# Vision-tower kernel: low-half row split for the first tiles moved to the Pool engine, with the routing, gate and tail schedule reordered on all engines

A Trainium2 kernel in raw Bass, reviewed for correctness before it was run.

## The reference

~~~python
import numpy as np
import jax
import jax.numpy as jnp
def _softmax(x, axis=-1):
    return jax.nn.softmax(x, axis=axis)
def _gelu(x):
    return jax.nn.gelu(x, approximate=True)
def _silu(x):
    return jax.nn.silu(x)
def _sigmoid(x):
    return jax.nn.sigmoid(x)
def _layernorm(x, axis=-1, eps=1e-05):
    m = jnp.mean(x, axis=axis, keepdims=True)
    v = jnp.var(x, axis=axis, keepdims=True)
    return (x - m) / jnp.sqrt(v + eps)
def _scatter_add(tgt, idx, src, axis=0):
    return tgt.at[idx].add(src)
def _segment_sum(src, seg, n):
    return jax.ops.segment_sum(src, seg, n)
kernel_name = 'mk_vit_tower_d1_tok_img768_r4_8af5f6'
def setup_inputs(seed: int=0):
    np.random.seed(seed)
    _w = jnp.asarray
    def _rec_inputs():
        import jax
        import jax.numpy as jnp
        _rk = jax.random.key(seed)
        x = -0.00016672 + 0.999947 * jax.random.normal(jax.random.fold_in(_rk, 1), (32, 3, 96, 96), jnp.float32)
        return x
    x = _rec_inputs()
    def _L0_tok_setup():
        import jax, jax.numpy as jnp
        import numpy as np
        B, C, H, W = (64, 3, 96, 96)
        P = 16
        EMBED = 192
        PATCH_DIM = C * P * P
        key = jax.random.key(seed)
        k1, k2, k3 = jax.random.split(key, 3)
        imgs = jax.random.normal(k1, (B, C, H, W), dtype=jnp.float32)
        bound = 1.0 / np.sqrt(PATCH_DIM)
        proj_w = jax.random.uniform(k2, (EMBED, PATCH_DIM), dtype=jnp.float32, minval=-bound, maxval=bound)
        proj_b = jax.random.uniform(k3, (EMBED,), dtype=jnp.float32, minval=-bound, maxval=bound)
        return {'imgs': imgs, 'proj_w': proj_w, 'proj_b': proj_b}
    _L0_tok_all = _L0_tok_setup()
    _L0_tok_in = {k: v for k, v in _L0_tok_all.items() if k in ('proj_w', 'proj_b')}
    del _L0_tok_all
    def _L0_attn_setup():
        import jax, jax.numpy as jnp
        import numpy as np
        QUAT = 4
        QMAX = float(2 ** QUAT - 1)
        HEADS = 12
        DIM_HEAD = 64
        def ste_round(x):
            return x + jax.lax.stop_gradient(jnp.round(x) - x)
        def fake_quant(q, s, z):
            zr = ste_round(z)
            return s * (jnp.clip(ste_round(q / s) + zr, 0.0, QMAX) - zr)
        key = jax.random.key(seed)
        k0, k1, k2, k3 = jax.random.split(key, 4)
        B, N, dim = (4, 512, 192)
        inner = HEADS * DIM_HEAD
        x = jax.random.normal(k0, (B, N, dim), jnp.float32)
        ww1 = jax.random.normal(k1, (3 * inner, dim), jnp.float32) * 0.02
        ww2 = jax.random.normal(k2, (dim, inner), jnp.float32) * 0.02
        bb2 = jax.random.normal(k3, (dim,), jnp.float32) * 0.02
        f = jnp.float32
        return {'x': x, 'ww1': ww1, 'ww2': ww2, 'bb2': bb2, 'sx1': f(0.27), 'zx1': f(8.0), 'sw1': f(0.0107), 'zw1': f(8.0), 'sq': f(0.15), 'zq': f(8.0), 'sk': f(0.15), 'zk': f(8.0), 'sa': f(1.0 / 15.0), 'za': f(0.0), 'sv': f(0.15), 'zv': f(8.0), 'sx2': f(0.05), 'zx2': f(8.0), 'sw2': f(0.0107), 'zw2': f(8.0)}
    _L0_attn_all = _L0_attn_setup()
    _L0_attn_in = {k: v for k, v in _L0_attn_all.items() if k in ('ww1', 'ww2', 'bb2', 'sx1', 'zx1', 'sw1', 'zw1', 'sq', 'zq', 'sk', 'zk', 'sa', 'za', 'sv', 'zv', 'sx2', 'zx2', 'sw2', 'zw2')}
    del _L0_attn_all
    def _L0_ffn_setup():
        import jax, jax.numpy as jnp
        import numpy as np
        B, T, E = (2, 256, 192)
        H = 768
        N_EXP = 4
        key = jax.random.key(seed)
        ks = jax.random.split(key, 8)
        s_e = 1.0 / np.sqrt(E)
        s_h = 1.0 / np.sqrt(H)
        return {'x': jax.random.normal(ks[0], (B, T, E), dtype=jnp.float32), 'Wg': jax.random.uniform(ks[1], (E, N_EXP), minval=-s_e, maxval=s_e, dtype=jnp.float32), 'bg': jax.random.uniform(ks[2], (N_EXP,), minval=-s_e, maxval=s_e, dtype=jnp.float32), 'W1': jax.random.uniform(ks[3], (N_EXP, E, H), minval=-s_e, maxval=s_e, dtype=jnp.float32), 'b1': jax.random.uniform(ks[4], (N_EXP, H), minval=-s_e, maxval=s_e, dtype=jnp.float32), 'W2': jax.random.uniform(ks[5], (N_EXP, H, E), minval=-s_h, maxval=s_h, dtype=jnp.float32), 'b2': jax.random.uniform(ks[6], (N_EXP, E), minval=-s_h, maxval=s_h, dtype=jnp.float32)}
    _L0_ffn_all = _L0_ffn_setup()
    _L0_ffn_in = {k: v for k, v in _L0_ffn_all.items() if k in ('Wg', 'bg', 'W1', 'b1', 'W2', 'b2')}
    del _L0_ffn_all
    return {'x': x, 'L0_tok_proj_w': _L0_tok_in['proj_w'], 'L0_tok_proj_b': _L0_tok_in['proj_b'], 'L0_attn_ww1': _L0_attn_in['ww1'], 'L0_attn_ww2': _L0_attn_in['ww2'], 'L0_attn_bb2': _L0_attn_in['bb2'], 'L0_attn_sx1': _L0_attn_in['sx1'], 'L0_attn_zx1': _L0_attn_in['zx1'], 'L0_attn_sw1': _L0_attn_in['sw1'], 'L0_attn_zw1': _L0_attn_in['zw1'], 'L0_attn_sq': _L0_attn_in['sq'], 'L0_attn_zq': _L0_attn_in['zq'], 'L0_attn_sk': _L0_attn_in['sk'], 'L0_attn_zk': _L0_attn_in['zk'], 'L0_attn_sa': _L0_attn_in['sa'], 'L0_attn_za': _L0_attn_in['za'], 'L0_attn_sv': _L0_attn_in['sv'], 'L0_attn_zv': _L0_attn_in['zv'], 'L0_attn_sx2': _L0_attn_in['sx2'], 'L0_attn_zx2': _L0_attn_in['zx2'], 'L0_attn_sw2': _L0_attn_in['sw2'], 'L0_attn_zw2': _L0_attn_in['zw2'], 'L0_ffn_Wg': _L0_ffn_in['Wg'], 'L0_ffn_bg': _L0_ffn_in['bg'], 'L0_ffn_W1': _L0_ffn_in['W1'], 'L0_ffn_b1': _L0_ffn_in['b1'], 'L0_ffn_W2': _L0_ffn_in['W2'], 'L0_ffn_b2': _L0_ffn_in['b2']}
def reference(x, L0_tok_proj_w, L0_tok_proj_b, L0_attn_ww1, L0_attn_ww2, L0_attn_bb2, L0_attn_sx1, L0_attn_zx1, L0_attn_sw1, L0_attn_zw1, L0_attn_sq, L0_attn_zq, L0_attn_sk, L0_attn_zk, L0_attn_sa, L0_attn_za, L0_attn_sv, L0_attn_zv, L0_attn_sx2, L0_attn_zx2, L0_attn_sw2, L0_attn_zw2, L0_ffn_Wg, L0_ffn_bg, L0_ffn_W1, L0_ffn_b1, L0_ffn_W2, L0_ffn_b2):
    import jax
    import jax.numpy as jnp
    def _L0_tok_ref(imgs, proj_w, proj_b):
        import jax, jax.numpy as jnp
        import numpy as np
        B, C, H, W = (64, 3, 96, 96)
        P = 16
        EMBED = 192
        PATCH_DIM = C * P * P
        b, c, h, w = imgs.shape
        p = P
        x = imgs.reshape(b, c, h // p, p, w // p, p)
        x = x.transpose(0, 2, 4, 1, 3, 5)
        x = x.reshape(b, h // p * (w // p), c * p * p)
        return jnp.einsum('bnd,ed->bne', x, proj_w) + proj_b
    def _L0_attn_ref(x, ww1, ww2, bb2, sx1, zx1, sw1, zw1, sq, zq, sk, zk, sa, za, sv, zv, sx2, zx2, sw2, zw2):
        import jax, jax.numpy as jnp
        import numpy as np
        QUAT = 4
        QMAX = float(2 ** QUAT - 1)
        HEADS = 12
        DIM_HEAD = 64
        def ste_round(x):
            return x + jax.lax.stop_gradient(jnp.round(x) - x)
        def fake_quant(q, s, z):
            zr = ste_round(z)
            return s * (jnp.clip(ste_round(q / s) + zr, 0.0, QMAX) - zr)
        B, N, dim = x.shape
        scale = DIM_HEAD ** (-0.5)
        qkv = fake_quant(x, sx1, zx1) @ fake_quant(ww1, sw1, zw1).T
        q, k, v = jnp.split(qkv, 3, axis=-1)
        def split_heads(t):
            return t.reshape(B, N, HEADS, DIM_HEAD).transpose(0, 2, 1, 3)
        q, k, v = map(split_heads, (q, k, v))
        dots = jnp.einsum('bhnd,bhmd->bhnm', fake_quant(q, sq, zq), fake_quant(k, sk, zk)) * scale
        a = jax.nn.softmax(dots, axis=-1)
        out = jnp.einsum('bhnm,bhmd->bhnd', fake_quant(a, sa, za), fake_quant(v, sv, zv))
        out = out.transpose(0, 2, 1, 3).reshape(B, N, HEADS * DIM_HEAD)
        return fake_quant(out, sx2, zx2) @ fake_quant(ww2, sw2, zw2).T + bb2
    def _L0_ffn_ref(x, Wg, bg, W1, b1, W2, b2):
        import jax, jax.numpy as jnp
        import numpy as np
        B, T, E = (2, 256, 192)
        H = 768
        N_EXP = 4
        gate_logits = jnp.einsum('bte,en->btn', x, Wg) + bg
        top = jnp.argmax(gate_logits, axis=-1)
        h = jax.nn.gelu(jnp.einsum('bte,neh->nbth', x, W1) + b1[:, None, None, :], approximate=False)
        y = jnp.einsum('nbth,nhe->nbte', h, W2) + b2[:, None, None, :]
        onehot = jax.nn.one_hot(top, N_EXP, dtype=x.dtype)
        out = jnp.einsum('nbte,btn->bte', y, onehot)
        return out
    h = _L0_tok_ref(x, L0_tok_proj_w, L0_tok_proj_b)
    h = h + _L0_attn_ref(_layernorm(h, axis=-1), L0_attn_ww1, L0_attn_ww2, L0_attn_bb2, L0_attn_sx1, L0_attn_zx1, L0_attn_sw1, L0_attn_zw1, L0_attn_sq, L0_attn_zq, L0_attn_sk, L0_attn_zk, L0_attn_sa, L0_attn_za, L0_attn_sv, L0_attn_zv, L0_attn_sx2, L0_attn_zx2, L0_attn_sw2, L0_attn_zw2)
    h = h + _L0_ffn_ref(_layernorm(h, axis=-1), L0_ffn_Wg, L0_ffn_bg, L0_ffn_W1, L0_ffn_b1, L0_ffn_W2, L0_ffn_b2)
    return h
_drawn_inputs = setup_inputs
def setup_inputs(seed=0):
    import zlib
    import numpy as np
    out = dict(_drawn_inputs(seed))
    spreads = {}
    factors = {}
    for name, (base, spread) in spreads.items():
        noise = np.random.default_rng([zlib.crc32(name.encode()), seed]).standard_normal(out[name].shape)
        drawn = base * np.exp(spread * noise) if base else spread * noise
        out[name] = jnp.asarray(drawn.astype(out[name].dtype))
    for name, factor in factors.items():
        out[name] = (out[name] * factor).astype(out[name].dtype)
    return out
~~~

## The kernel before

This version passed the check below.

Parts that the change does not touch are left out, as marked.

~~~python
from contextlib import ExitStack
import concourse.bass as bass
from concourse import mybir
F32 = mybir.dt.float32
BF16 = mybir.dt.bfloat16
F16 = mybir.dt.float16
I16 = mybir.dt.int16
I32 = mybir.dt.int32
U32 = mybir.dt.uint32
ALU = mybir.AluOpType
ACT = mybir.ActivationFunctionType
AX = mybir.AxisListType
P = 128
ROUND = 1.5 * 2.0 ** 23
QMAX = 15.0
EPS = 1e-5
WSCALE = 64.0
YB = 4
NCONST = 3 + 4 + 3 + 4 + 12 + 1 + 12 + 4 + 1
X1, W1Q, QQ, KQ, AQ, VQ, X2, W2Q = range(8)
def vit_kernel(nc, patches_d, proj_w_d, proj_b_d, quant_d, ww1_d, ww2_d, bb2_d,
               gate_w_d, gate_b_d, w1_d, b1_d, w2_d, b2_d, out_d):
    _, TT, KE, _ = patches_d.shape
    T = TT * P
    E = proj_w_d.shape[2]
    EC = E // 2
    TAIL = E - P
    NTOK = 36
    IMGS = T // NTOK
    PAIRS = IMGS // 2
    HEADS, DH = 12, 64
    INNER = HEADS * DH
    HB = INNER // P
    _, NEXP, HM = b1_d.shape
    HID = HM * P
    CH = 288
    CI = CH // NTOK
    CHUNKS = T // CH
    PPC = PAIRS // CHUNKS
    HT = HEADS * NTOK
    TRI = 3
    TR = TRI * NTOK
    TRIS = HEADS // TRI
    G3 = HEADS // (2 * TRI)
    SG = 2 * TRIS
    SLOT_TILES = (T + NEXP * (P - 1)) // P
    SLOTS = (NEXP - 1) * T + SLOT_TILES * P
    BLANKS = 3
    CENTRE_AT, GATES_AT = 5, 12
    KEEP_FROM, KEEP_TO = 2, 12
    WAVES = [(0, 4), (4, 7), (7, TT)]
    IDX = 2 * E + TAIL
    ROW = IDX + 4
    HI, LO = 2 * E, 2 * E + 2 * P
    QG, VG = HB // 2, PPC
    with ExitStack() as ctx:
        def sb(name, shape, dt=F32):
            return ctx.enter_context(nc.sbuf_tensor(name, shape, dt))
        def sem(name):
            return ctx.enter_context(nc.semaphore(name))
        def psum(name, shape):
            return ctx.enter_context(nc.psum_tensor(name, shape, F32))
        lin_bank = [psum(f"lin_bank{i}", [P, 2, 512]) for i in range(2)]
        score_bank = psum("score_bank", [P, 512])
        probT_bank = psum("probT_bank", [P, 512])
        head_bank = psum("head_bank", [P, 2, 512])
        proj_bank = [score_bank[:, SG * NTOK:SG * NTOK + E]] * (TT - 4) + [lin_bank[0][:, 0, 0:E], lin_bank[1][:, 0, 0:E], score_bank[:, 0:E], head_bank[:, 1, 0:E]]
        rowT_bank = [probT_bank[:, 256:512]] * 4 + [lin_bank[1][:, 0, 0:256], probT_bank[:, 256:512], head_bank[:, 0, 0:256], probT_bank[:, 256:512], lin_bank[0][:, 0, 0:256]]
# ... lines 69 to 112 left out
        QROW = G3 * CI * 4 * TR
# ... lines 114 to 118 left out
        VB = 2 * PPC - 1
# ... lines 120 to 169 left out
        FREE_TILES = len(homes)
# ... lines 171 to 182 left out
        slots_d = nc.dram_tensor("slots", (SLOTS, ROW), F32).ap()
# ... lines 184 to 187 left out
        stored = [sem(f"stored{b}") for b in range(YB)]
        w1_in = [sem(f"w1_in{e}") for e in range(NEXP)]
        w2_in = [sem(f"w2_in{e}") for e in range(NEXP)]
        patch_in = [sem(f"patch_in{t}") for t in range(TT)]
        ww1_in = [sem(f"ww1_in{s}") for s in range(3)]
        xs_in = [sem(f"xs_in{j}") for j in range(SLOT_TILES)]
        pool_step, nought_ok, ident_ok, pad_ok, qpad_ok, blank_ok, const_ok, setup, scales_ok, psum_clear = map(sem, (
            "pool_step", "nought_ok", "ident_ok", "pad_ok", "qpad_ok", "blank_ok", "const_ok", "setup", "scales_ok", "psum_clear"))
        w_int, w_quant, emb_ps, h_ok, stat_ok, aggr_ok, var_ok, rstd_ok, rscale_ok, norm_ok, xq_ok = map(sem, (
            "w_int", "w_quant", "emb_ps", "h_ok", "stat_ok", "aggr_ok", "var_ok", "rstd_ok", "rscale_ok",
            "norm_ok", "xq_ok"))
        hb_ok, xqT_ps, xqT_ok = map(sem, ("hb_ok", "xqT_ps", "xqT_ok"))
        lin_ps, lin_int, q_ok, k_ok, v_ok = map(sem, ("lin_ps", "lin_int", "q_ok", "k_ok", "v_ok"))
        s_ps, mx_ok, dif_ok, ex_ok, den_ok, rden_ok, aint_ok, aq_ok = map(sem, (
            "s_ps", "mx_ok", "dif_ok", "ex_ok", "den_ok", "rden_ok", "aint_ok", "aq_ok"))
        aT_ps, aT_ok, o_ps, o_int, o_ok = map(sem, ("aT_ps", "aT_ok", "o_ps", "o_int", "o_ok"))
        pr_ps, h2_ok, xn_ok, xhi_ok, xlo_ok, rowT_ps, rowT_ok, gate_ps = map(sem, (
            "pr_ps", "h2_ok", "xn_ok", "xhi_ok", "xlo_ok", "rowT_ps", "rowT_ok", "gate_ps"))
        centre_ps, gate_c_ok, scaled_ok = map(sem, ("centre_ps", "gate_c_ok", "scaled_ok"))
        whi_ok, wlo_ok, route, onehot_ok, count_ps, logit_ok, slot_ok, slot_row_ok, expert_ok = map(sem, (
            "whi_ok", "wlo_ok", "route", "onehot_ok", "count_ps", "logit_ok", "slot_ok", "slot_row_ok", "expert_ok"))
        slotT_ps, slotT_ok, up_ps, g_ok, ghi_ok, glo_ok, down_ps, res_ok, y_ok = map(sem, (
            "slotT_ps", "slotT_ok", "up_ps", "g_ok", "ghi_ok", "glo_ok", "down_ps", "res_ok", "y_ok"))
        STEPS = PAIRS - 1
        def lin_groups(i):
            if i == -1:
                return [("q", 0, n) for n in range(QG)] + [("k", 0, n) for n in range(QG)]
            if i == -0.5:
                return [("v", 0, n) for n in range(VG - 2)]
            out = []
            c, r = divmod(i, PPC)
            if i < 2:
                out.append(("v", 0, VG - 2 + i))
            if c + 1 < CHUNKS:
                if r == 0:
                    out += [("q", c + 1, n) for n in range(QG)]
                if r == 1:
# ... lines 225 to 227 left out
            return out
        def tiles_at(i, delay):
            return [t for t in range(TT) if i - delay == 4 + min(2 * t, PAIRS - 2)]
        lin_no, lin_order = {}, []
# ... lines 232 to 235 left out
        SPLITS = [(1, e, c) for e in range(NEXP) for c in range(2)] + [(2, e, c) for e in range(NEXP) for c in range(2)]
        EARLY = 2 * NEXP
        IN_STEPS = EARLY // 2
# ... lines 239 to 246 left out
        WCH = [(s, c) for s in range(3) for c in range(2)] + [(3, c) for c in range(2)]
# ... lines 248 to 263 left out
        def _(sp):
# ... lines 265 to 286 left out
            for b in range(BLANKS):
                sp.dma_start(slots_d[b * tiles * P:(b + 1) * tiles * P, :].rearrange("(j p) n -> p j n", p=P),
                             blank[:].unsqueeze(1).to_broadcast([P, tiles, ROW])).then_inc(blank_out, 16)
            for e in range(NEXP):
                if e == 0:
                    sp.wait_ge(emb_ps, TT)
                if e == 1:
                    sp.wait_ge(w_int, len(WCH))
                if e >= 2:
                    sp.wait_ge(wlo_ok, 2 * e - 2)
# ... lines 297 to 307 left out
        def _(pool):
            gp = nc.gpsimd
            steps = [0]
            def step(ins):
                steps[0] += 1
                ins.then_inc(pool_step, 1)
                pool.wait_ge(pool_step, steps[0])
            gp.memset(nought[:], 0.0).then_inc(nought_ok, 1)
            step(gp.memset(ident[:], 0.0))
            step(gp.affine_select(out=ident[:], in_=ident[:], compare_op=ALU.not_equal, fill=1.0, base=0,
                                  pattern=[[-1, P]], channel_multiplier=1))
            gp.tensor_copy(identb[:], ident[:]).then_inc(ident_ok, 1)
            gp.tensor_copy(identh[:], ident[:]).then_inc(ident_ok, 1)
            gp.memset(nhalf[:], -0.5).then_inc(ident_ok, 1)
            pool.wait_ge(ident_ok, 3)
            step(gp.memset(blank[:, 0:IDX], 0.0))
            gp.iota(blank[:, IDX:ROW].bitcast(I32), pattern=[[0, 4]], base=T, channel_multiplier=1).then_inc(blank_ok, 1)
            gp.iota(row[:, :, IDX:ROW].bitcast(I32), pattern=[[P, TT], [0, 4]], base=0,
                    channel_multiplier=1).then_inc(blank_ok, 1)
            gp.memset(row[:, :, IDX - TAIL // 2:IDX], 0.0).then_inc(const_ok, 1)
            step(gp.memset(before[:], 1.0))
            gp.affine_select(out=before[:], in_=before[:], compare_op=ALU.is_gt, fill=0.0, base=0,
                             pattern=[[1, P]], channel_multiplier=-1).then_inc(const_ok, 1)
            gp.memset(ones[:], 1.0).then_inc(const_ok, 1)
            gp.memset(averager[:], 1.0 / E).then_inc(const_ok, 1)
            gp.memset(onehot[:, TT], 0.0).then_inc(const_ok, 1)
            for e in range(NEXP):
                gp.memset(prio[:, e:e + 1], float(NEXP - e)).then_inc(const_ok, 1)
                if e:
                    gp.memset(earlier[:, e, 0:e], 1.0).then_inc(const_ok, 1)
                gp.memset(earlier[:, e, e:], 0.0).then_inc(const_ok, 1)
            for j in range(SLOT_TILES):
                gp.memset(tile_no[:, j:j + 1], float(j)).then_inc(const_ok, 1)
                gp.memset(tile_row[:, j:j + 1], float(j * P - T)).then_inc(const_ok, 1)
            for e in range(NEXP):
                gp.memset(region[:, e:e + 1], float(e * TT)).then_inc(const_ok, 1)
            def add_bias(t):
                if t == 0:
                    pool.wait_ge(bb2_in, 16)
                pool.wait_ge(norm_ok, t + 1)
                gp.tensor_tensor(row[:, t, 0:E], row[:, t, 0:E], bb2[:], ALU.add).then_inc(hb_ok, 1)
            for t in range(TT):
                pool.wait_ge(var_ok, t + 1)
                gp.tensor_tensor(rstd[:, t:t + 1], veps[:, t:t + 1], nhalf[:], ALU.pow).then_inc(rstd_ok, 1)
                if t >= 1:
                    add_bias(t - 1)
            add_bias(TT - 1)
            def scale(t):
                pool.wait_ge(var_ok, TT + t + 1)
                gp.tensor_tensor(rstd[:, t:t + 1], veps[:, t:t + 1], nhalf[:], ALU.pow).then_inc(rstd_ok, 1)
            def scatter(w, t0, t1):
                if w == 0:
                    pool.wait_ge(blank_out, 16 * BLANKS)
                    pool.wait_ge(const_ok, NCONST)
                pool.wait_ge(xlo_ok, t1)
                pool.wait_ge(xhi_ok, 2 * t1)
                pool.wait_ge(slot_ok, w + 1)
                for t in range(t0, t1):
                    gp.indirect_dma_start(out=slots_d, out_offset=bass.IndirectOffsetOnAxis(ap=slot[:, t:t + 1], axis=0),
                                          in_=row[:, t, :], in_offset=None,
                                          bounds_check=SLOTS - 1, oob_is_err=False).then_inc(scattered, 16)
            for t in range(5):
                scale(t)
            scatter(0, 0, 2)
            scale(5)
            scale(6)
            scatter(0, 2, 4)
            pool.wait_ge(var_ok, 2 * TT)
            gp.tensor_tensor(rstd[:, 7:TT], veps[:, 7:TT], nhalf[:].to_broadcast([P, 2]), ALU.pow).then_inc(rstd_ok, 2)
            scatter(1, 4, 7)
            scatter(2, 7, TT)
            for j in range(SLOT_TILES):
                pool.wait_ge(y_ok, j + 1)
                gp.indirect_dma_start(out=out_d, out_offset=bass.IndirectOffsetOnAxis(
                                          ap=xs(j)[:, IDX:IDX + 1].bitcast(I32), axis=0),
                                      in_=yo[:, j % YB, :], in_offset=None,
                                      bounds_check=T - 1, oob_is_err=False).then_inc(stored[j % YB], 16)
            for b in range(YB):
                pool.wait_ge(stored[b], 16 * (SLOT_TILES // YB))
        @block.scalar
        def _(act):
            a = nc.scalar
            def weights(n):
                s, w, wi, _ = weight_views(n)
                if WCH[n][0] < 3:
                    act.wait_ge(ww1_in[WCH[n][0]], 16)
                if 2 <= n < 6:
                    act.wait_ge(w_quant, n - 1)
                a.activation(wi, w, ACT.Copy, scale=inv[0:w.shape[0], s:s + 1]).then_inc(w_int, 1)
            def tokens_T(c):
                act.wait_ge(xqT_ps, c + 1)
# ... lines 399 to 401 left out
            def linear(x):
# ... lines 403 to 406 left out
                if kind == "v":
                    p = c * PPC + n
                    if p == 0:
                        act.wait_ge(w_quant, 6)
                    if p >= 2:
                        act.wait_ge(v_ok, p - 1)
                    a.activation(vint[:, p % 2].rearrange("p (s n) -> p s n", s=2), bank[:, :, 0:INNER // 2],
                                 ACT.Copy, scale=rv).then_inc(lin_int, 1)
                    return
                if c >= 1 and n == 0:
                    act.wait_ge(q_ok if kind == "q" else k_ok, 2 * c if kind == "q" else c)
                if kind == "k":
                    a.activation(kint[:, 2 * n:2 * n + 2], bank[:, :, 0:CH], ACT.Copy, scale=rk).then_inc(lin_int, 1)
                    return
                a.activation(qint[:, :, :, n], bank[:, :, 0:CH].rearrange(
                                 "p g (i n) -> p g i n", n=NTOK), ACT.Copy, scale=rq).then_inc(lin_int, 1)
            def split_high(n):
                if n < EARLY:
# ... lines 425 to 427 left out
                w, whi, _ = split_views(n)
                a.activation(whi, w, ACT.Copy, scale=WSCALE).then_inc(whi_ok, 1)
            def exponential(p):
                act.wait_ge(dif_ok, p + 1)
                if p >= 2:
                    act.wait_ge(aint_ok, p - 1)
                a.activation(ex[0:TR, p % 2], dif[0:TR, p % 2], ACT.Exp, scale=cexp[0:TR]).then_inc(ex_ok, 1)
            def output(p):
                act.wait_ge(o_ps, p + 1)
                if p == 0:
                    act.wait_ge(w_quant, len(WCH))
                if p >= 4 and p % 2 == 0:
                    act.wait_ge(o_ok, p // 2 - 1)
                dst = oint[:, p // 2 % 2, :, (p % 2) * 2 * NTOK:(p % 2 + 1) * 2 * NTOK]
                a.activation(dst.rearrange("p m (r n) -> p r m n", r=2),
                             head_bank[:, :, 0:HB * NTOK].rearrange("p r (m n) -> p r m n", m=HB),
                             ACT.Copy, scale=ro).then_inc(o_int, 1)
            def norm_high(t):
                act.wait_ge(xn_ok, t + 1)
                a.copy(row16[:, t, HI:HI + E], xn[:, t % 2]).then_inc(xhi_ok, 1)
                a.copy(row16[:, t, HI + E:HI + 2 * P], xn[:, t % 2, P:E]).then_inc(xhi_ok, 1)
            def probs_T(p):
                act.wait_ge(aT_ps, p + 1)
                if p >= 2:
                    act.wait_ge(o_ps, p - 1)
                a.copy(aT[:, p % 2], probT_bank[:, 0:HT // 2].bitcast(BF16)).then_inc(aT_ok, 1)
            def row_T(t):
                act.wait_ge(rowT_ps, t + 1)
                if t >= 3:
# ... lines 457 to 459 left out
            blocks = q[:].rearrange("p b n -> p (b n)").bitcast(F32)
            a.copy(blocks, nought[:].to_broadcast([P, blocks.shape[1]])).then_inc(qpad_ok, 1)
            pads = xqT[:].rearrange("p c i n -> p (c i n)").bitcast(F32)
            a.copy(pads, nought[0:EC].to_broadcast([EC, pads.shape[1]])).then_inc(pad_ok, 1)
            act.wait_ge(scales_ok, 1)
            act.wait_ge(pad_ok, 1)
# ... lines 466 to 487 left out
                if i >= 2:
                    output(i - 2)
                for x in lin_groups(i)[1:]:
                    linear(x)
                for t in tiles_at(i, 3):
                    norm_high(t)
                if i >= 1:
                    probs_T(i - 1)
                for t in tiles_at(i, 2):
                    row_T(t)
                for n in splits_at(i):
                    split_high(n)
            exponential(15)
            output(13)
            probs_T(14)
            norm_high(4)
            output(14)
            probs_T(15)
            output(15)
            row_T(5)
            row_T(6)
            split_high(12)
            norm_high(5)
            norm_high(6)
            split_high(13)
            split_high(14)
            row_T(7)
            row_T(8)
            norm_high(7)
            norm_high(8)
            split_high(15)
            act.wait_ge(const_ok, 1)
            a.activation(warm[:], nhalf[0:1], ACT.Gelu)
            act.wait_ge(b12_in, 32)
            act.wait_ge(expert_ok, 1)
            experts = load_experts(mybir.EngineType.Activation)
            def slots_T(j):
                act.wait_ge(slotT_ps, j + 1)
# ... lines 526 to 542 left out
        def _(dve):
# ... lines 544 to 571 left out
            def weights(n):
                s, w, wi, wq = weight_views(n)
                dve.wait_ge(w_int, n + 1)
                clip(wq, wi, s, w.shape[0]).then_inc(w_quant, 1)
            def moments(t, n):
                d.bn_stats(stats[:, n % 2], row[:, t, 0:E]).then_inc(stat_ok, 1)
# ... lines 578 to 580 left out
            def guard(t, n):
                dve.wait_ge(aggr_ok, n + 1)
                d.tensor_scalar(veps[:, t:t + 1], mv[:, t, 1:2], EPS, None, ALU.add).then_inc(var_ok, 1)
            def token_scale(t):
                dve.wait_ge(rstd_ok, t + 1)
                d.tensor_tensor(rscale[:, t:t + 1], rstd[:, t:t + 1], inv[:, X1:X1 + 1], ALU.mult).then_inc(rscale_ok, 1)
            def round_tokens(t):
                dve.wait_ge(rscale_ok, t + 1)
                d.tensor_scalar(xint[:, t % 2], row[:, t, 0:E], mv[:, t, 0:1], rscale[:, t:t + 1],
                                ALU.subtract, ALU.mult).then_inc(norm_ok, 1)
            def clip_tokens(t):
                dve.wait_ge(norm_ok, t + 1)
# ... lines 593 to 673 left out
            def centre_gate():
                dve.wait_ge(gate_in, 32)
                dve.wait_ge(centre_ps, 1)
                d.tensor_tensor(gate_c[:], gate_w[:], centre_bank.unsqueeze(1).to_broadcast([EC, 2, NEXP]),
                                ALU.subtract).then_inc(gate_c_ok, 1)
            def scaled(w):
                ts, n = wave(w)
                dve.wait_ge(gate_ps, ts.stop)
                dve.wait_ge(rstd_ok, TT + ts.stop)
                d.tensor_tensor(logit[:, ts], gate_bank[:, ts], each_expert(rstd[:, ts], n), ALU.mult).then_inc(scaled_ok, 1)
            def biased(w):
                ts, n = wave(w)
                if w == 0:
                    dve.wait_ge(gate_in, 32)
                    dve.wait_ge(const_ok, NCONST)
                dve.wait_ge(scaled_ok, w + 1)
                d.tensor_tensor(logit[:, ts], logit[:, ts], each_tile(gate_b[:], n), ALU.add).then_inc(logit_ok, 1)
            def best_of(w):
                ts, n = wave(w)
                dve.wait_ge(logit_ok, w + 1)
# ... lines 694 to 706 left out
            def picked(w):
                ts, n = wave(w)
                dve.wait_ge(route, done["best_rank", w])
                d.tensor_tensor(onehot[:, ts], logit[:, ts], each_expert(best[:, ts], n), ALU.is_equal).then_inc(onehot_ok, 1)
            def placed(w):
                ts, n = wave(w)
                dve.wait_ge(onehot_ok, w + 1)
                dve.wait_ge(count_ps, w + 1)
                routing(d.tensor_tensor(place[:, ts], count_bank[:, ts], onehot[:, ts], ALU.mult), "placed", w)
            def summed(w):
                ts, n = wave(w)
                dve.wait_ge(route, done["placed", w])
                routing(d.tensor_reduce(slot_f[:, ts], place[:, ts], AX.X, ALU.add), "summed", w)
            def slotted(w):
                ts, n = wave(w)
                dve.wait_ge(route, done["summed", w])
                d.tensor_copy(slot[:, ts], slot_f[:, ts]).then_inc(slot_ok, 1)
            def row_sum(p):
                dve.wait_ge(ex_ok, p + 1)
                d.tensor_reduce(den[0:TR, p % 2], groups(ex[0:TR, p % 2]), AX.X, ALU.add).then_inc(den_ok, 1)
# ... lines 727 to 735 left out
                dve.wait_ge(aint_ok, p + 1)
                if p >= 2:
                    dve.wait_ge(aT_ps, p - 1)
                clip(aq[0:TR, p % 2], aint[0:TR, p % 2], AQ, TR).then_inc(aq_ok, 1)
            def clip_outputs(n):
                dve.wait_ge(o_int, 2 * n + 2)
                clip(oT[:, :, n * 4 * NTOK:(n + 1) * 4 * NTOK], oint[:, n % 2], X2).then_inc(o_ok, 1)
            def project(t):
                dve.wait_ge(pr_ps, t + 1)
                dve.wait_ge(hb_ok, t + 1)
                d.scalar_tensor_tensor(row[:, t, 0:E], proj_bank[t], so, row[:, t, 0:E],
                                       ALU.mult, ALU.add).then_inc(h2_ok, 1)
            def row_moments(t):
                dve.wait_ge(h2_ok, t + 1)
                moments(t, TT + t)
            def norm(t):
                dve.wait_ge(rstd_ok, TT + t + 1)
                if t >= 2:
                    dve.wait_ge(xlo_ok, t - 1)
                d.tensor_scalar(xn[:, t % 2], row[:, t, 0:E], mv[:, t, 0:1], rstd[:, t:t + 1],
                                ALU.subtract, ALU.mult).then_inc(xn_ok, 1)
            def norm_low(t):
                dve.wait_ge(xhi_ok, 2 * t + 2)
                d.tensor_tensor(row16[:, t, LO:LO + E], xn[:, t % 2], row16[:, t, HI:HI + E],
                                ALU.subtract).then_inc(xlo_ok, 1)
            for i in range(STEPS):
                new, old = i >= 1, i >= 1
                p = i - 1
                for t in tiles_at(i, 1):
                    dve.wait_ge(pr_ps, t + 1)
                if new:
                    row_max(i)
                if i == CENTRE_AT + 1:
                    centre_gate()
                if i == STEPS - 1:
                    scaled(0)
                if old:
                    row_sum(p)
                if i == STEPS - 1:
                    biased(0)
                if new:
                    less_max(i)
                if i == STEPS - 1:
                    best_of(0)
                if i == 1:
                    token_scale(TT - 1)
                    round_tokens(TT - 1)
                    clip_tokens(TT - 1)
                    for n in range(TT - 2, len(WCH)):
                        weights(n)
                for t in tiles_at(i, 1):
                    project(t)
                clipped = clips_of(i - 1) if i else []
                values = [x for x in clipped if x[0] == "v"]
                if old:
                    inverse(p)
                if i >= 4 and i % 2 == 0:
                    clip_outputs(i // 2 - 2)
                for x in values[:1]:
                    linear(x)
                for t in tiles_at(i, 1):
                    row_moments(t)
                if i == STEPS - 1:
                    marked(0)
                if old:
                    product(p)
                for x in values[1:]:
                    linear(x)
                if i == STEPS - 1:
                    ranked(0)
                for t in tiles_at(i, 2):
                    norm(t)
                if i == STEPS - 1:
                    best_rank(0)
                    clip_probs(p)
                    picked(0)
                for t in tiles_at(i, 4):
                    norm_low(t)
                if old and i < STEPS - 1:
                    clip_probs(p)
                for t in tiles_at(i, 1):
                    variance(t, TT + t)
                for x in clipped:
                    if x[0] != "v":
                        linear(x)
                for t in tiles_at(i, 1):
                    guard(t, TT + t)
                if i < STEPS - 1:
                    for n in splits_at(i - 1):
                        if n < IN_STEPS:
                            split_low(n)
            row_max(15)
            row_sum(14)
            less_max(15)
            inverse(14)
            product(14)
            clip_probs(14)
            row_sum(15)
            placed(0)
            inverse(15)
            summed(0)
            product(15)
            slotted(0)
            clip_probs(15)
            clip_outputs(6)
            norm_low(4)
            project(5)
            row_moments(5)
            variance(5, TT + 5)
            guard(5, TT + 5)
            project(6)
            row_moments(6)
            variance(6, TT + 6)
            guard(6, TT + 6)
            clip_outputs(7)
            norm(5)
            norm(6)
            norm_low(5)
            scaled(1)
            biased(1)
            best_of(1)
            marked(1)
            ranked(1)
            project(7)
            best_rank(1)
            row_moments(7)
            picked(1)
            norm_low(6)
            project(8)
            variance(7, TT + 7)
            row_moments(8)
            placed(1)
            variance(8, TT + 8)
            summed(1)
            dve.wait_ge(aggr_ok, 2 * TT)
            d.tensor_scalar(veps[:, 7:TT], mv[:, 7:TT, 1], EPS, None, ALU.add).then_inc(var_ok, 2)
            slotted(1)
            norm(7)
            norm(8)
            scaled(2)
            biased(2)
            best_of(2)
            marked(2)
            norm_low(7)
            ranked(2)
            best_rank(2)
            norm_low(8)
            picked(2)
            placed(2)
            summed(2)
            slotted(2)
            rstep(d.tensor_scalar(ntile[:], count_bank[:, TT], 1.0 / P, (P - 1) / 2 / P, ALU.mult, ALU.add))
            rstep(d.tensor_tensor(prod[:], earlier[:], each_tile(ntile[:], NEXP), ALU.mult))
            rstep(d.tensor_reduce(first[:], prod[:], AX.X, ALU.add))
            rstep(d.tensor_tensor(started[:], each_expert(tile_no[:], SLOT_TILES), each_tile(first[:], SLOT_TILES),
                                  ALU.is_ge))
            rstep(d.tensor_reduce(expert_f[:], started[:], AX.X, ALU.add))
            rstep(d.tensor_tensor(start_of[:], started[:], each_tile(first[:], SLOT_TILES), ALU.mult))
            rstep(d.tensor_reduce(first_of[:], start_of[:], AX.X, ALU.max))
# ... lines 895 to 918 left out
            def g_low(j, half):
                ms = slice(half * HM // 2, (half + 1) * HM // 2)
                dve.wait_ge(ghi_ok, 2 * j + half + 1)
                d.tensor_tensor(gs[:, j % 2, 1, ms], g[:, j % 2, ms], gs[:, j % 2, 0, ms],
                                ALU.subtract).then_inc(glo_ok, 1)
            for j in range(SLOT_TILES):
                g_high(j, 0)
# ... lines 926 to 935 left out
        def _(pe):
            mm = nc.tensor.matmul
            def embed(t):
                pe.wait_ge(patch_in[t], 16)
                if t >= 3:
                    pe.wait_ge(h_ok, t - 2 if t < TT - 1 else t - 1)
                for kc in range(KE):
                    last = mm(emb_bank[t][:, 0:E], patches[:, t, kc], proj_w[:, kc], start=kc == 0, stop=kc == KE - 1)
                last.then_inc(emb_ps, 1)
            def tokens_T(c):
# ... lines 946 to 952 left out
                last.then_inc(xqT_ps, 1)
            def linear(x, keep=False):
                kind, c, n = x
                j = lin_no[x]
# ... lines 957 to 961 left out
                if n == 0:
                    pe.wait_ge(xqT_ok, c + 1)
                    pe.wait_ge(w_quant, {"q": 2, "k": 4, "v": 6}[kind])
                for half in range(2):
                    for kc in range(2):
# ... lines 967 to 1025 left out
            def project(t):
# ... lines 1027 to 1031 left out
                pe.wait_ge(o_ok, -(-(t + 1) * P // (4 * NTOK)))
                pe.wait_ge(w_quant, len(WCH))
                for m in range(HB):
                    last = mm(proj_bank[t], oT[:, m, t * P:(t + 1) * P], ww2q[:, m], start=m == 0,
                              stop=m == HB - 1)
                last.then_inc(pr_ps, 1)
            def row_T(t):
                if 1 <= t < TT - 1 and t != 6:
                    pe.wait_ge(rowT_ok, t)
# ... lines 1041 to 1047 left out
            def centre_gate():
                pe.wait_ge(gate_in, 32)
                pe.wait_ge(const_ok, NCONST)
                for c in range(2):
                    last = mm(centre_bank, averager[:], gate_w[:, c], start=c == 0, stop=c == 1)
                last.then_inc(centre_ps, 1)
            def gate(t):
                pe.wait_ge(rowT_ok, t + 1)
                pe.wait_ge(gate_c_ok, 1)
                pe.wait_ge(lin_int, len(lin_order))
                for w, (t0, t1) in enumerate(WAVES):
                    if w and t0 <= t < t1:
# ... lines 1060 to 1063 left out
                last.then_inc(gate_ps, 1)
            def count(w):
                t0, t1 = WAVES[w]
                end = t1 + (t1 == TT)
                pe.wait_ge(onehot_ok, w + 1)
                pe.wait_ge(const_ok, NCONST)
                pe.wait_ge(lin_int, len(lin_order))
                if w:
                    pe.wait_ge(slot_ok, w)
# ... lines 1073 to 1077 left out
                mm(bank[:, t0:t1], ones[:],
                   region[:].unsqueeze(1).to_broadcast([P, t1 - t0, NEXP]), start=False, stop=True).then_inc(count_ps, 1)
            def keep(bank, n):
                for x in range(n):
                    mm(bank, ones[:], ww2q[:].rearrange("p m n -> p (m n)")[:, 0:512], start=True, stop=True)
# ... lines 1083 to 1100 left out
            for i in range(STEPS):
                pe.wait_ge(dif_ok, i + 1)
                for t in tiles_at(i, 1):
                    pe.wait_ge(h2_ok, t + 1)
                if i == CENTRE_AT:
                    centre_gate()
                scores(i + 1)
                if i == KEEP_FROM:
                    pe.wait_ge(w_quant, len(WCH))
                    pe.wait_ge(const_ok, NCONST)
                for x in lin_groups(i)[:1]:
                    linear(x, KEEP_FROM <= i < KEEP_TO)
                if 2 <= i < CHUNKS:
                    pe.wait_ge(aT_ok, i - 1)
                    tokens_T(i)
                if i >= KEEP_TO:
                    pe.wait_ge(lin_int, len(lin_order))
                    keep(lin_bank[0][:, 0], 3)
                for t in tiles_at(i, 0):
                    if i < STEPS - 1:
                        project(t)
                if i >= 2:
                    attend(i - 2)
                if i >= KEEP_TO:
                    keep(lin_bank[0][:, 0], 3)
                for x in lin_groups(i)[1:]:
                    linear(x, KEEP_FROM <= i < KEEP_TO)
                if i == GATES_AT:
                    for t in range((GATES_AT - 6) // 2):
                        gate(t)
                for t in tiles_at(i, 2):
                    pe.wait_ge(aT_ok, i - 1)
                    row_T(t)
                if i >= 1:
                    probs_T(i - 1)
                if i > GATES_AT:
                    for t in tiles_at(i, 3):
                        gate(t)
            attend(13)
            count(0)
            pe.wait_ge(dif_ok, PAIRS)
            keep(score_bank[:], 2)
            probs_T(14)
            project(5)
            attend(14)
            probs_T(15)
            pe.wait_ge(rowT_ok, 5)
            project(6)
            keep(score_bank[:], 1)
            attend(15)
            keep(score_bank[:], 2)
            row_T(5)
            gate(4)
            row_T(6)
            gate(5)
            gate(6)
            project(7)
            project(8)
            pe.wait_ge(h2_ok, 6)
            keep(lin_bank[0][:, 0], 2)
            count(1)
            row_T(7)
            row_T(8)
            gate(7)
            gate(8)
            count(2)
            def pieces(x):
                return [x[:, HI:HI + P], x[:, LO:LO + P], x[:, HI + P:HI + 2 * P], x[:, LO + P:LO + 2 * P]]
            def slots_T(j):
                pe.wait_ge(xs_in[j], 16)
                if j >= 2:
                    pe.wait_ge(slotT_ok, j - 1)
                out = slotT_bank[j % 2][:, 0:2 * P].bitcast(F16).rearrange("p (s n) -> p s n", s=4)
# ... lines 1174 to 1176 left out
            PASSES = [(0, 0), (0, 1), (1, 0), (2, 2), (2, 3)]
# ... lines 1178 to 1222 left out
            for j in range(SLOT_TILES):
                pe.wait_ge(slotT_ok, j + 1)
                if j == 1:
                    pe.wait_ge(wlo_ok, len(SPLITS))
                for m in range(HM):
                    up(j, m)
# ... lines 1229 to 1240 left out
_OUT = ((32, 36, 192), "float32")
def kernel(**inputs):
# ... lines 1243 to 1277 left out
    for name, arr in arrays.items():
        sent[f"in_{name}"] = np.ascontiguousarray(arr)
        args.append(nc.dram_tensor(f"in_{name}", arr.shape, mybir.dt.from_np(arr.dtype), kind="ExternalInput").ap())
    args.append(nc.dram_tensor("out_0", (tok, emb), F32, kind="ExternalOutput").ap())
# ... lines 1282 to 1285 left out
~~~

## The change

The change takes load off the Vector engine near the end of attention. Pool computes the fp16 low half of the normalised rows for the first four tiles, counted by a new semaphore `pool_lo_ok`, and Vector keeps the other five on `xlo_ok`. Wave-0 routing (`scaled`, `best_of`, `placed`, `summed`, `slotted`) is interleaved with the last softmax steps so that slots are known sooner and the first scatter can take three tiles. On TensorE, `count(0)`, `gate(3)`, `gate(4)` and `row_T(5)` move earlier, and idle time at step 1 is filled with warm-up matmuls.

~~~diff
--- before.py
+++ after.py
@@ -46,8 +46,9 @@
     SLOT_TILES = (T + NEXP * (P - 1)) // P
     SLOTS = (NEXP - 1) * T + SLOT_TILES * P
     BLANKS = 3
     CENTRE_AT, GATES_AT = 5, 12
+    POOL_LOWS = 4
     KEEP_FROM, KEEP_TO = 2, 12
     WAVES = [(0, 4), (4, 7), (7, TT)]
     IDX = 2 * E + TAIL
     ROW = IDX + 4
@@ -202,8 +203,9 @@
             "s_ps", "mx_ok", "dif_ok", "ex_ok", "den_ok", "rden_ok", "aint_ok", "aq_ok"))
         aT_ps, aT_ok, o_ps, o_int, o_ok = map(sem, ("aT_ps", "aT_ok", "o_ps", "o_int", "o_ok"))
         pr_ps, h2_ok, xn_ok, xhi_ok, xlo_ok, rowT_ps, rowT_ok, gate_ps = map(sem, (
             "pr_ps", "h2_ok", "xn_ok", "xhi_ok", "xlo_ok", "rowT_ps", "rowT_ok", "gate_ps"))
+        pool_lo_ok = sem("pool_lo_ok")
         centre_ps, gate_c_ok, scaled_ok = map(sem, ("centre_ps", "gate_c_ok", "scaled_ok"))
         whi_ok, wlo_ok, route, onehot_ok, count_ps, logit_ok, slot_ok, slot_row_ok, expert_ok = map(sem, (
             "whi_ok", "wlo_ok", "route", "onehot_ok", "count_ps", "logit_ok", "slot_ok", "slot_row_ok", "expert_ok"))
         slotT_ps, slotT_ok, up_ps, g_ok, ghi_ok, glo_ok, down_ps, res_ok, y_ok = map(sem, (
@@ -358,21 +360,30 @@
             def scatter(w, t0, t1):
                 if w == 0:
                     pool.wait_ge(blank_out, 16 * BLANKS)
                     pool.wait_ge(const_ok, NCONST)
-                pool.wait_ge(xlo_ok, t1)
+                if t1 > POOL_LOWS:
+                    pool.wait_ge(xlo_ok, t1 - POOL_LOWS)
+                else:
+                    pool.wait_ge(pool_lo_ok, t1)
                 pool.wait_ge(xhi_ok, 2 * t1)
                 pool.wait_ge(slot_ok, w + 1)
                 for t in range(t0, t1):
                     gp.indirect_dma_start(out=slots_d, out_offset=bass.IndirectOffsetOnAxis(ap=slot[:, t:t + 1], axis=0),
                                           in_=row[:, t, :], in_offset=None,
                                           bounds_check=SLOTS - 1, oob_is_err=False).then_inc(scattered, 16)
+            def norm_low(t):
+                pool.wait_ge(xhi_ok, 2 * t + 2)
+                gp.tensor_tensor(row16[:, t, LO:LO + E], xn[:, t % 2], row16[:, t, HI:HI + E],
+                                 ALU.subtract).then_inc(pool_lo_ok, 1)
             for t in range(5):
                 scale(t)
-            scatter(0, 0, 2)
-            scale(5)
-            scale(6)
-            scatter(0, 2, 4)
+                if t:
+                    norm_low(t - 1)
+            scatter(0, 0, 3)
+            pool.wait_ge(var_ok, TT + 7)
+            gp.tensor_tensor(rstd[:, 5:7], veps[:, 5:7], nhalf[:].to_broadcast([P, 2]), ALU.pow).then_inc(rstd_ok, 2)
+            scatter(0, 3, 4)
             pool.wait_ge(var_ok, 2 * TT)
             gp.tensor_tensor(rstd[:, 7:TT], veps[:, 7:TT], nhalf[:].to_broadcast([P, 2]), ALU.pow).then_inc(rstd_ok, 2)
             scatter(1, 4, 7)
             scatter(2, 7, TT)
@@ -502,10 +513,10 @@
             probs_T(14)
             norm_high(4)
             output(14)
             probs_T(15)
+            row_T(5)
             output(15)
-            row_T(5)
             row_T(6)
             split_high(12)
             norm_high(5)
             norm_high(6)
@@ -750,9 +761,12 @@
                 moments(t, TT + t)
             def norm(t):
                 dve.wait_ge(rstd_ok, TT + t + 1)
                 if t >= 2:
-                    dve.wait_ge(xlo_ok, t - 1)
+                    if t - 2 < POOL_LOWS:
+                        dve.wait_ge(pool_lo_ok, t - 1)
+                    else:
+                        dve.wait_ge(xlo_ok, t - 1 - POOL_LOWS)
                 d.tensor_scalar(xn[:, t % 2], row[:, t, 0:E], mv[:, t, 0:1], rstd[:, t:t + 1],
                                 ALU.subtract, ALU.mult).then_inc(xn_ok, 1)
             def norm_low(t):
                 dve.wait_ge(xhi_ok, 2 * t + 2)
@@ -766,18 +780,16 @@
                 if new:
                     row_max(i)
                 if i == CENTRE_AT + 1:
                     centre_gate()
-                if i == STEPS - 1:
-                    scaled(0)
-                if old:
+                if old and i < STEPS - 1:
                     row_sum(p)
-                if i == STEPS - 1:
-                    biased(0)
                 if new:
                     less_max(i)
                 if i == STEPS - 1:
-                    best_of(0)
+                    scaled(0)
+                    row_sum(p)
+                    biased(0)
                 if i == 1:
                     token_scale(TT - 1)
                     round_tokens(TT - 1)
                     clip_tokens(TT - 1)
@@ -788,8 +800,10 @@
                 clipped = clips_of(i - 1) if i else []
                 values = [x for x in clipped if x[0] == "v"]
                 if old:
                     inverse(p)
+                if i == STEPS - 1:
+                    best_of(0)
                 if i >= 4 and i % 2 == 0:
                     clip_outputs(i // 2 - 2)
                 for x in values[:1]:
                     linear(x)
@@ -808,10 +822,8 @@
                 if i == STEPS - 1:
                     best_rank(0)
                     clip_probs(p)
                     picked(0)
-                for t in tiles_at(i, 4):
-                    norm_low(t)
                 if old and i < STEPS - 1:
                     clip_probs(p)
                 for t in tiles_at(i, 1):
                     variance(t, TT + t)
@@ -824,19 +836,19 @@
                     for n in splits_at(i - 1):
                         if n < IN_STEPS:
                             split_low(n)
             row_max(15)
+            less_max(15)
+            placed(0)
             row_sum(14)
-            less_max(15)
+            summed(0)
             inverse(14)
+            slotted(0)
             product(14)
             clip_probs(14)
             row_sum(15)
-            placed(0)
             inverse(15)
-            summed(0)
             product(15)
-            slotted(0)
             clip_probs(15)
             clip_outputs(6)
             norm_low(4)
             project(5)
@@ -848,20 +860,19 @@
             variance(6, TT + 6)
             guard(6, TT + 6)
             clip_outputs(7)
             norm(5)
+            scaled(1)
             norm(6)
-            norm_low(5)
-            scaled(1)
             biased(1)
             best_of(1)
             marked(1)
+            norm_low(5)
             ranked(1)
             project(7)
             best_rank(1)
             row_moments(7)
             picked(1)
-            norm_low(6)
             project(8)
             variance(7, TT + 7)
             row_moments(8)
             placed(1)
@@ -869,12 +880,13 @@
             summed(1)
             dve.wait_ge(aggr_ok, 2 * TT)
             d.tensor_scalar(veps[:, 7:TT], mv[:, 7:TT, 1], EPS, None, ALU.add).then_inc(var_ok, 2)
             slotted(1)
+            norm_low(6)
+            scaled(2)
             norm(7)
+            biased(2)
             norm(8)
-            scaled(2)
-            biased(2)
             best_of(2)
             marked(2)
             norm_low(7)
             ranked(2)
@@ -1118,8 +1130,11 @@
                     keep(lin_bank[0][:, 0], 3)
                 for t in tiles_at(i, 0):
                     if i < STEPS - 1:
                         project(t)
+                if i > GATES_AT:
+                    for t in tiles_at(i, 3):
+                        gate(t)
                 if i >= 2:
                     attend(i - 2)
                 if i >= KEEP_TO:
                     keep(lin_bank[0][:, 0], 3)
@@ -1132,28 +1147,28 @@
                     pe.wait_ge(aT_ok, i - 1)
                     row_T(t)
                 if i >= 1:
                     probs_T(i - 1)
-                if i > GATES_AT:
-                    for t in tiles_at(i, 3):
-                        gate(t)
+                if i == 1:
+                    pe.wait_ge(w_quant, len(WCH))
+                    pe.wait_ge(const_ok, NCONST)
+                    keep(head_bank[:, 0], 5)
+            count(0)
             attend(13)
-            count(0)
             pe.wait_ge(dif_ok, PAIRS)
             keep(score_bank[:], 2)
             probs_T(14)
             project(5)
             attend(14)
             probs_T(15)
             pe.wait_ge(rowT_ok, 5)
+            gate(4)
             project(6)
-            keep(score_bank[:], 1)
+            row_T(5)
             attend(15)
             keep(score_bank[:], 2)
-            row_T(5)
-            gate(4)
+            gate(5)
             row_T(6)
-            gate(5)
             gate(6)
             project(7)
             project(8)
             pe.wait_ge(h2_ok, 6)
~~~

## The check

The check is the build for the chip, then a run in the instruction-level simulator with its race detector on. The run must end, and the outputs must be finite and agree with the reference within bounds. The ways it can end:

A. it passes
B. a data race: two accesses to the same memory (SBUF, PSUM or DRAM) that nothing orders, a PSUM bank conflict among them
C. a semaphore race: a wait that different increments can meet, or an increment or clear that is not ordered with a wait and can change what the wait sees
D. deadlock or hang: instructions wait on each other for ever, whether the build finds the cycle, the simulator stops, or the run times out
E. NaN or inf turns up in an output or on the way
F. wrong values: finite, but they differ from the reference by more than the check allows
G. a read of memory that was never written or still holds another tile's data, or an access out of bounds
H. the build refuses the kernel: no space, an operand or instruction that the hardware rules do not allow, or a check of the builder such as low-precision accumulation
I. the chip stops the program with an error

## The review, before the run

Sizes: T=1152, TT=9, PAIRS=16, STEPS=15. `tiles_at(i, d)` puts tile t at i = 4+2t+d.

**Split low halves.** Pool runs scale(0), scale(1), low(0), …, scale(4), low(3), so `pool_lo_ok` ends at 4. Vector runs tiles 4 to 8, so `xlo_ok` ends at 5.
- `norm(t)` for t=2..5 waits `pool_lo_ok` 1..4. For t=6..8 it waits `xlo_ok` 1..3. Each is exactly the reader of tile t-2 in the same `xn` buffer.
- Scatter waits are `pool_lo_ok` 3, then 4, then `xlo_ok` 3 and 5. All are right.
- Pool reads `xn` after `xhi_ok`, which ACT raises after `xn_ok`. This is safe.
- A hidden wait on the old `xlo_ok` total would hang. None is visible.

**Scales.** `rstd_ok` counts 9+5+2+2=18, and `var_ok` reaches 16 before the paired pow on columns 5:7. `norm(5)` needs 15 and gets 16. Pool reaches that pow after `slot_ok` 1, which Vector raises well before `guard(5)`. There is no cycle.

**Wave-0 routing.** `placed(0)` waits for `count(0)`. That needs only `picked(0)` and PE step 14, both before it. `less_max(14)` and `less_max(15)` now precede `row_sum`. Their `dif` buffers were last read by exponentials 12 and 13, already covered by `row_sum(12)` and `row_sum(13)`. This is safe.

**Warm-up in `head_bank` at i==1.** `attend(0)` first writes it at i=2 on the same engine. `w_quant` 8 comes from Vector before `clip_probs(0)`, which `probs_T(0)` has already required, so the wait cannot deadlock. Embedding reads on Vector precede it.

**Vector tail.** `scaled(2)` before `norm(7)` needs gates 7 and 8. Those need ACT `row_T(7)` and `row_T(8)`, which follow `norm_high(6)`; `norm(6)` is already issued. There is no cycle.

**Transposes in the TensorE tail.** This place deserves the least trust. `rowT_bank[5]` is `probT_bank[:, 256:512]`. ACT's `probs_T` reads `probT_bank[:, 0:HT // 2]`, columns 0 to 215 of the same one-bank tensor.
- The old order was `probs_T(15)`, …, `attend(15)`, …, `row_T(5)`. `attend(15)` consumes `aT` and so must wait for `aT_ok` 16, meaning ACT's copy has finished.
- The new order is `probs_T(15)`, `pe.wait_ge(rowT_ok, 5)`, `gate(4)`, `project(6)`, `row_T(5)`, `attend(15)`. The implied wait now comes after the transpose.

The replacement waits do not cover it:
- `rowT_ok` 5 is ACT's step-14 copy.
- `project(6)` needs `o_ok` 7, from `clip_outputs(6)`, which waits only `o_int` 14.
- A wait on `h2_ok` 6, if `row_T` has one, reaches ACT no further than through `norm_low(4)` and `xhi_ok` 10.
- ACT issues `norm_high(4)` before `output(14)` and `probs_T(15)`, so none of these proves the copy is done.

The loop guards the same hazard at its call site: `pe.wait_ge(aT_ok, i - 1)` then `row_T(t)`. The tail call has no such line. The columns are disjoint, so no value is overwritten. But the Trainium skill's page "PSUM — Partial Sum Buffer" says a TensorE write and a ScalarE read in one bank and quadrant collide even at disjoint columns. The kernel orders its other shared banks this way too: `dve.wait_ge(pr_ps, t + 1)` comes before `row_max`.

An `aT_ok` wait inside the unseen lines of PE `row_T` would close this. The old code did not need one.

**Other tail points.** `row_T(6)` reuses `head_bank[:, 0]` after `output(15)`. The old order also needed a hidden wait there, so it should still hold. ACT's `row_T(5)` before `output(15)` matches PE's new order and creates no cycle.

**Numerics.** The arithmetic is the same subtraction into fp16, on another engine. Warm-up results are overwritten before any read.

Chances: A 0.36, B 0.52, C 0.02, D 0.05, E 0.01, F 0.01, G 0.01, H 0.02, I 0.00.

Forecast: B.

## The result

The version failed with a data race.

~~~text
PsumBankConflict: PSUM bank conflict (core 0): PE WRITE(probT_bank) and the earlier Activation READ(probT_bank) both use PSUM bank 5, partitions 0-31, and nothing orders them: the earlier instruction is Activation instruction #128 and engine PE is only synchronized with Activation instructions through #126. Two engines may not access one 2048-byte PSUM bank within the same 32-partition quadrant at the same time, reads included and whether or not their bytes overlap (here partitions 0-127 on Activation and 0-95 on PE): the bank is one single-ported RAM per partition and the hardware does not arbitrate. On trn2 the NEFF runs to completion and NRT reports TRAINIUM_NC_ERROR_TYPE_PSUM_COLLISION (NRT_EXEC_COMPLETED_WITH_ERR, code 1004), a colliding read can return corrupted data and a colliding Activation or DVE write is mostly dropped; measured for every pairing of a PE write, an Activation read or write and a DVE read or write in one block, clean across quadrants and across banks. Order the two with a semaphore wait, or put them on different banks. (neuron-cc's scheduler fences such pairs, in a pass concourse does not run; Tile serializes the accesses to each PSUM bank.)
Prior Instruction I-720 : ACT TensorCopy wait:S[o_ps]>=14 out=[dt.bfloat16@aT_set+432:[[864, 128], [1, 432]]] in=[dt.bfloat16@probT_bank_set:[[1024, 128], [1, 432]]]  update:S[aT_ok]++1
Current Instruction I-3768 :  PE Matmult wait:S[h2_ok]>=6 out=[dt.float32@probT_bank_set+256:[[512, 96], [1, 128]]] in=[dt.float32@ident_set:[[128, 128], [1, 128]], dt.float32@row_set+2260:[[4068, 128], [1, 96]]] start_tensor_calc=True stop_tensor_calc=True is_transpose=True tile_size=(128, 128) tile_position=(0, 0) 
~~~

## The repair

A later version passed the same check. Against the failing version:

~~~diff
--- before.py
+++ after.py
@@ -508,20 +508,20 @@
                     row_T(t)
                 for n in splits_at(i):
                     split_high(n)
             exponential(15)
             output(13)
             probs_T(14)
             norm_high(4)
             output(14)
             probs_T(15)
+            output(15)
             row_T(5)
-            output(15)
             row_T(6)
             split_high(12)
             norm_high(5)
             norm_high(6)
             split_high(13)
             split_high(14)
             row_T(7)
             row_T(8)
             norm_high(7)
@@ -1157,23 +1157,23 @@
             pe.wait_ge(dif_ok, PAIRS)
             keep(score_bank[:], 2)
             probs_T(14)
             project(5)
             attend(14)
             probs_T(15)
             pe.wait_ge(rowT_ok, 5)
             gate(4)
             project(6)
+            attend(15)
             row_T(5)
-            attend(15)
-            keep(score_bank[:], 2)
+            keep(score_bank[:], 1)
+            row_T(6)
             gate(5)
-            row_T(6)
             gate(6)
             project(7)
             project(8)
             pe.wait_ge(h2_ok, 6)
             keep(lin_bank[0][:, 0], 2)
             count(1)
             row_T(7)
             row_T(8)
             gate(7)
~~~

## Which parts matter

Each of these was run through the same check:

- only the part of the repair at lines 517 to 518 (from `row_T(5)`) of the failing version: failed with a data race, as before
- only the part of the repair at lines 1166 to 1170 (from `row_T(5)`) of the failing version: passed the check

## Why

The failing pair can be counted out from the message. The earlier instruction waits `S[o_ps]>=14`. In ACT's `probs_T(p)` that wait is `act.wait_ge(o_ps, p - 1)`, so p = 15. Its output offset of 432 is the odd half of `aT`, which agrees. It reads columns 0 to 215 of `probT_bank` (432 bf16 values).

The later instruction reads `row_set+2260`. A partition of `row` holds 4068 elements for 9 tiles, or 452 each, and 2260 / 452 = 5. This is PE's `row_T(5)`, writing from column 256 of the same bank, as `rowT_bank[5]` says. The columns are disjoint, but the bank is one and the partitions overlap.

In the version before, PE ran `probs_T(15)`, then `attend(15)`, then `row_T(5)`. `attend(15)` multiplies by what ACT's `probs_T(15)` wrote to `aT`. Its wait for that copy therefore also kept the later transpose off the bank. `attend`'s body is left out above, so this wait is inferred from the data it needs and from the passing runs.

The change moved `row_T(5)` ahead of `attend(15)`. What remains before it says nothing about the copy:
- `pe.wait_ge(rowT_ok, 5)` concerns ACT's `row_T(4)`, a step-14 copy.
- `project(6)` waits `o_ok` 7 (ceil(7·128/144)). That comes from `clip_outputs(6)`, which waits `o_int` 14, so it reaches ACT's `output(13)`.
- The transpose's own `S[h2_ok]>=6` is Vector's `project(5)`. It follows `norm_low(4)`, which waits `xhi_ok` 10, so it reaches the second copy of ACT's `norm_high(4)`.

ACT then still has `output(14)` and `probs_T(15)` to run. If the message's numbers count these ACT operations one by one, `norm_high(4)`'s second copy is #126, `output(14)` #127 and `probs_T(15)` #128. That fits "only synchronized with Activation instructions through #126". How the tool numbers separate waits is not shown.

The repair has two places. On PE it puts `attend(15)` before `row_T(5)`, so the transpose again follows the wait for the last probability copy. The run with only the PE part passed. The run with only the ACT part, which puts `output(15)` back before `row_T(5)`, failed with a data race as before. The ACT lines therefore have nothing to do with the fault. That matches the code: `probs_T(15)` comes before both of the swapped ACT calls, and moving them gives PE no new wait.

The PE part is a cure and does not merely silence the check, because the transpose is really held until the read is over. The same part also shortens `keep(score_bank[:], 2)` to 1 and moves `row_T(6)` before `gate(5)`. Neither orders PE against ACT's `probs_T(15)` ahead of `row_T(5)`, since both come after it. They were not run separately.

A smaller repair would keep the failing order and write `pe.wait_ge(aT_ok, PAIRS)` before `row_T(5)`. This is the tail form of the loop's `pe.wait_ge(aT_ok, i - 1)` before `row_T(t)` (not run).

Nothing in the runs implicates the moved low halves, `pool_lo_ok`, the wave-0 reordering or the warm-up matmuls. The version with the PE part alone contains all of them and passed. The message does not say how close in time the two accesses would have come.

## On a chip

Yes, whenever the two accesses overlap in time. The Trainium skill's page "PSUM — Partial Sum Buffer" reports that a TensorE write and a ScalarE read in one bank and quadrant raise `PSUM_COLLISION` even at disjoint columns, that the run ends with status 1004, and that colliding reads mostly return wrong data, which here would be probabilities of the last pair. Whether they would overlap in this schedule is not shown.

## The review in hindsight

The review was right in letter, bank and instruction pair. The step that decided it was to ask what the old `attend(15)` had guaranteed besides its own operands: "The implied wait now comes after the transpose." It then traced the main remaining waits (`rowT_ok` 5, `o_ok` 7 and a possible `h2_ok` 6) to show that none proves the copy finished; it did not list the other waits of `gate(4)`. The message bears this out with `wait:S[h2_ok]>=6` on the transpose and synchronisation ending two ACT instructions short of the copy.

Two further steps held up. The review did not accept disjoint columns as safety, and it set the unguarded tail call beside the loop's guarded `row_T(t)`. It also said that a wait in the omitted lines of `row_T` could still have closed the gap, which was a fair limit on what it could read. Its remark that ACT's `row_T(5)` before `output(15)` creates no cycle agrees with the PE-only run, which kept that ACT order and passed.

## What to carry to other kernels

When an instruction is moved past another on an in-order engine, list every wait of the one it passed: such a wait may have protected a bank that the moved instruction touches. For each PSUM access, name the last access by each other engine to the same bank and quadrant, disjoint columns included, and find the wait that proves that very access finished. Where a loop guards a hazard at its call site, look for the same guard at each hand-written call after the loop.
